# Earlier start of each convolution pass: split first high piece, reordered first-pair rounds, new piece boundaries

A Trainium2 kernel in raw Bass, reviewed for correctness before it was run.

## The reference

~~~python
import numpy as np
import jax
import jax.numpy as jnp
def _softmax(x, axis=-1):
    return jax.nn.softmax(x, axis=axis)
def _gelu(x):
    return jax.nn.gelu(x, approximate=True)
def _silu(x):
    return jax.nn.silu(x)
def _sigmoid(x):
    return jax.nn.sigmoid(x)
def _layernorm(x, axis=-1, eps=1e-05):
    m = jnp.mean(x, axis=axis, keepdims=True)
    v = jnp.var(x, axis=axis, keepdims=True)
    return (x - m) / jnp.sqrt(v + eps)
def _scatter_add(tgt, idx, src, axis=0):
    return tgt.at[idx].add(src)
def _segment_sum(src, seg, n):
    return jax.ops.segment_sum(src, seg, n)
kernel_name = 'mk_conv_preact_d1_conv_nchw128_r2_c775bd'
def setup_inputs(seed: int=0):
    np.random.seed(seed)
    _w = jnp.asarray
    def _rec_inputs():
        import jax
        import jax.numpy as jnp
        _gk = jax.random.key(seed)
        x = -0.0002091 + 1 * jax.random.normal(jax.random.fold_in(_gk, 1), (32, 64, 56, 56), jnp.float32)
        return x
    x = _rec_inputs()
    def _L0_conv_setup():
        import jax, jax.numpy as jnp
        import numpy as np
        from jax import lax
        BN_EPS = 1e-05
        W_BITS = 8
        def quantize_weight(w, bits):
            qmax = 2.0 ** (bits - 1) - 1.0
            scale = jnp.max(jnp.abs(w)) / qmax
            wq = jnp.round(w / scale) * scale
            return w + lax.stop_gradient(wq - w)
        def conv3x3(x, w, b):
            y = lax.conv_general_dilated(x, w, window_strides=(1, 1), padding=((1, 1), (1, 1)), dimension_numbers=('NCHW', 'OIHW', 'NCHW'))
            return y + b[None, :, None, None]
        def batchnorm(x, gamma, beta):
            mu = jnp.mean(x, axis=(0, 2, 3), keepdims=True)
            var = jnp.var(x, axis=(0, 2, 3), keepdims=True)
            xhat = (x - mu) * lax.rsqrt(var + BN_EPS)
            return gamma[None, :, None, None] * xhat + beta[None, :, None, None]
        key = jax.random.key(seed)
        ks = jax.random.split(key, 5)
        N, C, H, W = (32, 64, 56, 56)
        x = jax.random.normal(ks[0], (N, C, H, W), dtype=jnp.float32)
        w1 = jax.random.normal(ks[1], (C, C, 3, 3), dtype=jnp.float32) * 0.05
        b1 = jax.random.normal(ks[2], (C,), dtype=jnp.float32) * 0.01
        w2 = jax.random.normal(ks[3], (C, C, 3, 3), dtype=jnp.float32) * 0.05
        b2 = jax.random.normal(ks[4], (C,), dtype=jnp.float32) * 0.01
        return {'x': x, 'w1': w1, 'b1': b1, 'gamma1': jnp.ones((C,), jnp.float32), 'beta1': jnp.zeros((C,), jnp.float32), 'w2': w2, 'b2': b2, 'gamma2': jnp.ones((C,), jnp.float32), 'beta2': jnp.zeros((C,), jnp.float32)}
    _L0_conv_all = _L0_conv_setup()
    _L0_conv_in = {k: v for k, v in _L0_conv_all.items() if k in ('w1', 'b1', 'gamma1', 'beta1', 'w2', 'b2', 'gamma2', 'beta2')}
    del _L0_conv_all
    return {'x': x, 'L0_conv_w1': _L0_conv_in['w1'], 'L0_conv_b1': _L0_conv_in['b1'], 'L0_conv_gamma1': _L0_conv_in['gamma1'], 'L0_conv_beta1': _L0_conv_in['beta1'], 'L0_conv_w2': _L0_conv_in['w2'], 'L0_conv_b2': _L0_conv_in['b2'], 'L0_conv_gamma2': _L0_conv_in['gamma2'], 'L0_conv_beta2': _L0_conv_in['beta2']}
def reference(x, L0_conv_w1, L0_conv_b1, L0_conv_gamma1, L0_conv_beta1, L0_conv_w2, L0_conv_b2, L0_conv_gamma2, L0_conv_beta2):
    import jax
    import jax.numpy as jnp
    def _L0_conv_ref(x, w1, b1, gamma1, beta1, w2, b2, gamma2, beta2):
        import jax, jax.numpy as jnp
        import numpy as np
        from jax import lax
        BN_EPS = 1e-05
        W_BITS = 8
        def quantize_weight(w, bits):
            qmax = 2.0 ** (bits - 1) - 1.0
            scale = jnp.max(jnp.abs(w)) / qmax
            wq = jnp.round(w / scale) * scale
            return w + lax.stop_gradient(wq - w)
        def conv3x3(x, w, b):
            y = lax.conv_general_dilated(x, w, window_strides=(1, 1), padding=((1, 1), (1, 1)), dimension_numbers=('NCHW', 'OIHW', 'NCHW'))
            return y + b[None, :, None, None]
        def batchnorm(x, gamma, beta):
            mu = jnp.mean(x, axis=(0, 2, 3), keepdims=True)
            var = jnp.var(x, axis=(0, 2, 3), keepdims=True)
            xhat = (x - mu) * lax.rsqrt(var + BN_EPS)
            return gamma[None, :, None, None] * xhat + beta[None, :, None, None]
        identity = x
        out = conv3x3(x, quantize_weight(w1, W_BITS), b1)
        out = jax.nn.relu(batchnorm(out, gamma1, beta1))
        out = conv3x3(out, quantize_weight(w2, W_BITS), b2)
        out = batchnorm(out, gamma2, beta2)
        out = jax.nn.relu(out + identity)
        return out
    def _gn(v, G=32, eps=1e-05):
        B_, C_, H_, W_ = v.shape
        g = v.reshape(B_, G, C_ // G, H_, W_)
        m = jnp.mean(g, axis=(2, 3, 4), keepdims=True)
        s = jnp.var(g, axis=(2, 3, 4), keepdims=True)
        return ((g - m) / jnp.sqrt(s + eps)).reshape(v.shape)
    def _ln_c(v, eps=1e-06):
        m = jnp.mean(v, axis=1, keepdims=True)
        s = jnp.var(v, axis=1, keepdims=True)
        return (v - m) / jnp.sqrt(s + eps)
    def _ln_t(v, eps=1e-05):
        m = jnp.mean(v, axis=-1, keepdims=True)
        s = jnp.var(v, axis=-1, keepdims=True)
        return (v - m) / jnp.sqrt(s + eps)
    def _to_tokens(v):
        B_, C_, H_, W_ = v.shape
        return v.reshape(B_, C_, H_ * W_).transpose(0, 2, 1)
    def _from_tokens(t, like):
        B_, C_, H_, W_ = like.shape
        return t.transpose(0, 2, 1).reshape(B_, C_, H_, W_)
    x = x + _L0_conv_ref(_gn(x), L0_conv_w1, L0_conv_b1, L0_conv_gamma1, L0_conv_beta1, L0_conv_w2, L0_conv_b2, L0_conv_gamma2, L0_conv_beta2)
    return x
_drawn_inputs = setup_inputs
def setup_inputs(seed=0):
    import zlib
    import numpy as np
    out = dict(_drawn_inputs(seed))
    spreads = {'L0_conv_gamma1': (1.0, 0.2),
     'L0_conv_beta1': (0.0, 0.1),
     'L0_conv_gamma2': (1.0, 0.2),
     'L0_conv_beta2': (0.0, 0.1)}
    factors = {}
    for name, (base, spread) in spreads.items():
        noise = np.random.default_rng([zlib.crc32(name.encode()), seed]).standard_normal(out[name].shape)
        drawn = base * np.exp(spread * noise) if base else spread * noise
        out[name] = jnp.asarray(drawn.astype(out[name].dtype))
    for name, factor in factors.items():
        out[name] = (out[name] * factor).astype(out[name].dtype)
    return out
~~~

## The kernel before

This version passed the check below.

Parts that the change does not touch are left out, as marked.

~~~python
from contextlib import ExitStack
import concourse.bass as bass
from concourse import mybir
F32 = mybir.dt.float32
F16 = mybir.dt.float16
BF16 = mybir.dt.bfloat16
U32 = mybir.dt.uint32
ALU = mybir.AluOpType
ACT = mybir.ActivationFunctionType
AX = mybir.AxisListType
P = 128
GN_EPS = 1e-5
BN_EPS = 1e-5
QMAX = 127.0
ROUND = 12582912.0
GN_SCALE = 512.0
GN_GAIN = GN_SCALE * 2.0 ** 0.5
BN_SCALE = 64.0
def conv_block_kernel(nc, x, w1, b1, g1, be1, w2, b2, g2, be2, out):
    NIMG, C, H, W = x.shape
    assert C == 64 and H == 56 and W == 56 and NIMG == 32
    NP = NIMG // 2
    PIX = H * W
    J = H // 2
    KB = J + 1
    AREA = 2 * KB * W
    RB = 7
    CH = RB * W
    NQ = J // RB
    NT = C * 9
    RES = 13
    SPILL = NP - RES
    LEAD = 2
    NJ = 2
    NPC = 5
    BUF = (0, 1, 2, 1)
    GN_CHUNK = 8 * W
    NGN = PIX // GN_CHUNK
    PAIR2 = [*range(SPILL, NP), *range(SPILL)]
    SLOT2 = [t + SPILL if t < RES - SPILL else t - (RES - SPILL) for t in range(NP)]
    IN_PSUM = 1
    AGAIN = (7,)
    RELOADED = {NP - 2: 4, NP - 1: 5}
# ... lines 44 to 47 left out
    FREE = SLOT2[NP - 1]
    TWO_PASS = (0, 4, 5, 6)
    RING = [u for u in range(NP) if u not in TWO_PASS]
    CUTS0 = [0, CH, 2 * CH, 4 * CH, 6 * CH, PIX]
    PARTS0 = len(CUTS0) - 1
    STORES = [PARTS0, 2, 2, 2, 2, 2, 1, 1, 1, 1, 1, 1, 1, 1, 1, 1]
    STRIP = AREA - PIX
    EARLY = RES * STRIP
    IN_STRIPS = 4
    CUTS2 = {u: (0, EARLY if u == IN_STRIPS else PIX // 2, PIX) for u in TWO_PASS}
    ACT_MADE = [*((t, j) for t in range(3) for j in range(1, 4)), (4, None)]
    SUMMED = [(4, 0), (4, 2), (4, 3)] + [(t, q) for t in range(5, 13) for q in (1, 0, 2, 3)] + [(13, 0), (13, 2), (14, 0), (14, 2), (15, 0)]
    BN_PLAN = {4: [(0, 0)], 5: [(0, 1), (0, 2)], 6: [(0, 3), (1, 0)], 7: [(1, 1), (1, 2)], 8: [(1, 3), (2, 0)],
               9: [(2, 1), (2, 2)], 10: [(2, 3), (3, 0)], 11: [(3, 1), (3, 2)], 12: [(3, 3)],
               14: [(4, 1), (13, 1), (13, 3), (14, 1)], 15: [(14, 3), (15, 1), (15, 2), (15, 3)]}
    BN_ORDER = [[r for t in sorted(BN_PLAN) for r in BN_PLAN[t]], [(t, q) for t in range(NP) for q in range(NQ)]]
    BN_GROUPS = ((16, 22, 23, 24), (16, 32, 48, 60, 63, 64))
    assert sorted([*SUMMED, *BN_ORDER[0]]) == BN_ORDER[1]
    SPILL_AT = (6, 8, 10)
    LOAD_BEHIND = {0: (5,), 1: (6,), 2: (7, 8), 3: (9, 10), 4: (11,), 5: (12,)}
    with ExitStack() as ctx:
        def sb(name, shape, dt):
            return ctx.enter_context(nc.sbuf_tensor(name, shape, dt))
        def psum(name, shape, dt):
            return ctx.enter_context(nc.psum_tensor(name, shape, dt))
        def sem(name):
            return ctx.enter_context(nc.semaphore(name))
        y1_spill = nc.dram_tensor("y1_spill", [SPILL, P, AREA], F32, kind="Internal").ap()
        y2_spill = nc.dram_tensor("y2_spill", [SPILL - 1, P, PIX], F32, kind="Internal").ap()
# ... lines 77 to 155 left out
        evac_scale_ready = sem("evac_scale_ready")
        x0_loaded = [sem(f"x0_loaded{n}") for n in range(NGN)]
        x_loaded = [None, *[sem(f"x_loaded{t}") for t in range(1, NP)]]
        gn_tuples = sem("gn_tuples")
        gn_aggregated = sem("gn_aggregated")
        gn_swapped = sem("gn_swapped")
        gn_var_ready = sem("gn_var_ready")
        gn_sd_ready = sem("gn_sd_ready")
        gn_chain = sem("gn_chain")
        gn_pool = sem("gn_pool")
        gn_scale_ready = sem("gn_scale_ready")
        gn_coef_ready = sem("gn_coef_ready")
        act_ready = sem("act_ready")
        direct_act = [sem(f"direct_act{n}") for n in (1, 2)]
        hi_ready = [sem(f"hi_ready{n}") for n in (1, 2)]
        lo_ready = [sem(f"lo_ready{n}") for n in (1, 2)]
        round_done = [sem(f"round_done{n}") for n in (1, 2)]
        evacuated = [sem(f"evacuated{n}") for n in (1, 2)]
        bn_seen = [sem(f"bn_seen{n}") for n in (1, 2)]
        squared = sem("squared")
        half_taken = sem("half_taken")
        half_seen = sem("half_seen")
        bn_step = [sem(f"bn_step{n}") for n in (1, 2)]
        bn_sums = [sem(f"bn_sums{n}") for n in (1, 2)]
        bn_combined = [sem(f"bn_combined{n}") for n in (1, 2)]
        bn_chain = [sem(f"bn_chain{n}") for n in (1, 2)]
        bn_var_ready = [sem(f"bn_var_ready{n}") for n in (1, 2)]
        bn_sd_ready = [sem(f"bn_sd_ready{n}") for n in (1, 2)]
        bn_coef_ready = [sem(f"bn_coef_ready{n}") for n in (1, 2)]
        halo_done = sem("halo_done")
        y1_spilled = [sem(f"y1_spilled{n}") for n in range(SPILL)]
# ... lines 187 to 209 left out
        again_hi1 = sem("again_hi1")
        again_lo1 = sem("again_lo1")
        again_conv1 = sem("again_conv1")
        again_hi2 = sem("again_hi2")
        again_act2 = sem("again_act2")
        again_lo2 = sem("again_lo2")
        again_conv2 = sem("again_conv2")
        stored = [sem(f"stored{u}") for u in range(NP)]
        A1, B1, A2, B2 = bn_w[:, 0, 8:9], bn_w[:, 0, 9:10], bn_w[:, 1, 8:9], bn_w[:, 1, 9:10]
        def pair_view(t, i):
            return t[2 * i:2 * i + 2].rearrange("n c h w -> (n c) (h w)")
        def piece(ap, ph, j):
            flat = lambda a: a.rearrange("p s r w -> p s (r w)")
            if ph == 0:
                v = ap[:, 0:2 * (J - 1) * W].rearrange("p (s r w) -> p s r w", s=2, w=W)
                first, stop = ((0, 10), (10, 17), (17, 24), (24, J - 1))[j]
                return [flat(v[:, :, first:stop])] + ([ap[:, 2 * (J - 1) * W:PIX]] if j == 3 else [])
            v = ap.rearrange("p (s r w) -> p s r w", s=2, w=W)
            first, stop = ((0, 9), (9, 16), (16, 23), (23, KB))[j]
            return [flat(v[:, :, first:stop])]
        def whole(ap, ph):
            return ap[:, 0:PIX] if ph == 0 else ap
        def slot_of(ph, t):
            return slots[:, (t % RES) if ph == 0 else SLOT2[t]]
        first_beta, first_b = (again_w[:, 3 + len(AGAIN) + n:4 + len(AGAIN) + n] for n in range(2))
        def hi_of(t):
            return split[:, t % 2, 0]
        def lo_of(t):
            return split[:, t % 2, 1]
        def round_rows(slot, ph, q):
            if ph == 0:
# ... lines 241 to 256 left out
        def bank_of(ph, t, q, a):
            if (ph, t, q) == (1, NP - 1, NQ - 1):
                return conv_ps[:, NQ - 1, a]
            return conv_ps[:, BUF[q], a]
        def rounds_of(ap, first, stop):
            return ap.rearrange("p (s m) -> p s m", s=2)[:, :, first * CH:stop * CH]
        def banked(ap, u, k):
            if u == IN_PSUM or u in AGAIN:
                return rounds_of(ap, k, k + 1)
# ... lines 266 to 270 left out
        def again_sums1(q):
            return conv_ps[:, 0, :, 0:CH + W] if q == 0 else sums_in(q)
        def again_rows2(ap, q):
            v = ap.rearrange("p (s r m) -> p s r m", s=2, m=W)
            first = 0 if q == 0 else RB * q + 1
            return v[:, :, first:RB * q + RB + 1].rearrange("p s r m -> p s (r m)")
        def half_of(u, k):
            return slice(CUTS2[u][k], CUTS2[u][k + 1])
        def strips(ap):
            return ap.rearrange("p (s m) -> p s m", s=RES)
        def nth(u, k):
# ... lines 282 to 289 left out
        def _(sp):
# ... lines 291 to 297 left out
            for t in range(1, 4):
                load_in_quarters(t)
            sp.wait_ge(round_done[0], 1)
            load_in_quarters(4)
            for t in range(NP):
                s = t % RES
                v = slots[:, s].rearrange("p (s r w) -> p s r w", s=2, w=W)
                sp.wait_ge(evacuated[0], NQ * (t + 1))
                if t >= 1:
                    sp.wait_ge(halo_done, 32 * t)
                sp.dma_start(v[C:P, :, 0, :], v[0:C, :, J, :]).then_inc(halo_done, 16)
                sp.dma_start(v[0:C, :, 0, :], v[C:P, :, 1, :]).then_inc(halo_done, 16)
                for later in LOAD_BEHIND.get(t, ()):
                    if later == RES - 1:
                        sp.wait_ge(lo_ready[0], NQ + 1)
                    load_in_quarters(later)
                if t in SPILL_AT:
# ... lines 315 to 321 left out
            for n in range(SPILL - 1):
                sp.wait_ge(evacuated[1], NQ * (n + 2))
                sp.dma_start(y2_spill[n], slots[:, SLOT2[n + 1], 0:PIX]).then_inc(y2_spilled[n], 16)
            for t in range(SPILL):
                sp.wait_ge(evacuated[1], NQ * (t + SPILL + 1))
                sp.wait_ge(bn_seen[1], NQ * (t + 1))
                if t >= 1:
                    sp.wait_ge(y2_spilled[t - 1], 16)
                sp.dma_start(slots[:, SLOT2[NP - SPILL + t]], y1_spill[t]).then_inc(y1_loaded[t], 16)
            def load(u):
                first = EARLY if u == IN_STRIPS else 0
                sp.dma_start(x3[u][:, first:], pair_view(x, PAIR3[u])[:, first:]).then_inc(x3_loaded[u], 16)
            def wait_stored(u):
                sp.wait_ge(stored[u], 16 * STORES[u])
            def wait_out(u):
                if u in TWO_PASS:
                    sp.wait_ge(two_out, first_two(u) + 2)
                else:
                    sp.wait_ge(ring_out, nth(u, NQ - 1))
            sp.wait_ge(evacuated[1], NQ * (2 * SPILL + 1))
            sp.wait_ge(lo_ready[1], NQ)
            load(7)
# ... lines 344 to 414 left out
        def _(pool):
# ... lines 416 to 438 left out
            STEPS = 7
            for t in range(NJ, NP):
# ... lines 441 to 444 left out
                nc.gpsimd.tensor_tensor(tmp(0), gn_mv[:, m, 0:1], gn_swap[:, m, 0:1], ALU.subtract).then_inc(gn_pool, 1)
                nc.gpsimd.tensor_tensor(gn_sum[:, m, :], gn_mv[:, m, :], gn_swap[:, m, :], ALU.add).then_inc(gn_pool, 1)
                pool.wait_ge(gn_pool, base + 1)
                nc.gpsimd.tensor_scalar(tmp(1), tmp(0), tmp(0), 0.5, ALU.mult, ALU.mult).then_inc(gn_pool, 1)
                pool.wait_ge(gn_pool, base + 3)
                nc.gpsimd.tensor_scalar(tmp(2), gn_sum[:, m, 1:2], tmp(1), 2 * GN_EPS, ALU.add, ALU.add).then_inc(gn_pool, 1)
                pool.wait_ge(gn_pool, base + 4)
                nc.gpsimd.tensor_tensor(tmp(3), tmp(2), neg_half, ALU.pow).then_inc(gn_pool, 1)
                pool.wait_ge(gn_pool, base + 5)
                nc.gpsimd.tensor_scalar(tmp(4), tmp(3), tmp(3), tmp(2), ALU.mult, ALU.mult).then_inc(gn_pool, 1)
                pool.wait_ge(gn_pool, base + 6)
                nc.gpsimd.tensor_scalar(tmp(5), tmp(4), -0.5 * GN_GAIN, 1.5 * GN_GAIN, ALU.mult, ALU.add).then_inc(gn_pool, 1)
                pool.wait_ge(gn_pool, base + 7)
                nc.gpsimd.tensor_tensor(gn_s_all[:, t:t + 1], tmp(5), tmp(3), ALU.mult).then_inc(gn_scale_ready, 1)
                pool.wait_ge(gn_scale_ready, t - NJ + 1)
                nc.gpsimd.tensor_scalar(gn_b_all[:, t:t + 1], gn_s_all[:, t:t + 1], gn_sum[:, m, 0:1], -0.5, ALU.mult,
                                        ALU.mult).then_inc(gn_coef_ready, 1)
            evacuation_scale(1)
            pool.wait_ge(wmat_ready, 2)
            pool.wait_ge(round_done[0], NQ * NP)
            nc.gpsimd.memset(skip_diag, 0.0).then_inc(diag_clear, 1)
            pool.wait_ge(diag_clear, 1)
# ... lines 467 to 486 left out
        def _(sc):
# ... lines 488 to 496 left out
            def wait_source(ph, t):
                if ph == 0:
                    sc.wait_ge(gn_coef_ready, t + 1)
                elif t >= NP - SPILL:
                    sc.wait_ge(y1_loaded[t - (NP - SPILL)], 16)
                else:
                    sc.wait_ge(halo_done, 32 * (PAIR2[t] + 1))
            def hi_whole(ph, t):
                func, bias, scale = affine(ph, t)
                wait_source(ph, t)
                nc.scalar.activation(whole(hi_of(t), ph), whole(slot_of(ph, t), ph), func, bias=bias,
                                     scale=scale).then_inc(hi_ready[ph], NQ)
            def hi_piece(ph, t, j):
                func, bias, scale = affine(ph, t)
                if j == 0:
                    wait_source(ph, t)
                for h, a in zip(piece(hi_of(t), ph, j), piece(slot_of(ph, t), ph, j)):
                    ins = nc.scalar.activation(h, a, func, bias=bias, scale=scale)
                ins.then_inc(hi_ready[ph], 1)
            def hi_and_act(t, j):
                hi_piece(0, t, j)
                func, bias, scale = affine(0, t)
                for a in piece(slot_of(0, t), 0, j):
                    ins = nc.scalar.activation(a, a, func, bias=bias, scale=scale)
                ins.then_inc(act_ready, 1)
            def act_whole(t):
                func, bias, scale = affine(0, t)
                a = whole(slot_of(0, t), 0)
                nc.scalar.activation(a, a, func, bias=bias, scale=scale).then_inc(act_ready, 1)
            def evacuate(ph, t, q):
                sc.wait_ge(round_done[ph], NQ * t + q + 1)
                if ph == 1 and q == 0 and t < 2:
                    if t == 0:
                        sc.wait_ge(hi_ready[1], NQ)
                        sc.wait_ge(direct_act[1], NQ)
                    else:
                        sc.wait_ge(lo_ready[1], 2 * NQ)
                dst = round_rows(slot_of(ph, t), ph, q)
                src, bias, scale = conv_ps[:, BUF[q], :, 0:CH], par[:, 3 * ph:3 * ph + 1], evac_scale[:, ph:ph + 1]
                total = None
                if ph == 0 and (t, q) in SUMMED:
                    n = SUMMED.index((t, q))
                    total = ysums[:, 0, n:n + 1]
                if (ph, t, q) == (0, NP - 1, NQ - 1):
                    nc.scalar.activation(dst[:, 1], src[:, 1], ACT.Identity, bias=bias, scale=scale).then_inc(half_taken, 1)
                    sc.wait_ge(half_seen, 1)
                    dst, src = dst[:, 0], src[:, 0]
                nc.scalar.activation(dst, src, ACT.Identity, bias=bias, scale=scale, accum_out=total).then_inc(evacuated[ph], 1)
            def sum_squares(t, q):
                if (t, q) in SUMMED:
# ... lines 547 to 551 left out
            def weight_round(n):
                sc.wait_ge(inverse_ready, n + 1)
                nc.scalar.activation(wraw[n], wraw[n], ACT.Identity, bias=pos_round,
                                     scale=wstat[0:C, n + 2:n + 3]).then_inc(rounded, 1)
            def weight_quantise(n, first, stop):
                if first == 0:
                    sc.wait_ge(rounded, n + 1)
# ... lines 559 to 722 left out
        def _(dve):
# ... lines 724 to 770 left out
            def conv2_matrix():
                dve.wait_ge(transposed, 2)
                nc.vector.tensor_scalar(wmat[1][:, :, :].rearrange("p t o -> p (t o)"), wt_ps[:, 0:NT], pow2[:, 0:1], None,
                                        ALU.mult).then_inc(wmat_ready, 1)
            def gn_stats(t, first=0, stop=NGN):
                m = t % 2
                if first == 0:
# ... lines 778 to 787 left out
            def gn_aggregate(t):
                m = t % 2
                dve.wait_ge(gn_tuples, t + 1)
                if t >= 2:
                    dve.wait_ge(gn_coef_ready, t - 1)
                nc.vector.bn_aggr(gn_mv[:, m, :], gn_tup[:, m].rearrange("p a b -> p (a b)")).then_inc(gn_aggregated, 1)
                dve.wait_ge(gn_aggregated, t + 1)
                nc.vector.stream_shuffle(gn_swap[:, m, :], gn_mv[:, m, :], [n ^ 1 for n in range(32)]).then_inc(gn_swapped, 1)
            def gn_variance(t):
# ... lines 797 to 801 left out
                gn_step(nc.vector.tensor_scalar(tmp(1), tmp(0), tmp(0), 0.5, ALU.mult, ALU.mult))
                nc.vector.tensor_scalar(tmp(2), gn_sum[:, m, 1:2], tmp(1), 2 * GN_EPS, ALU.add, ALU.add).then_inc(gn_var_ready, 1)
            def gn_coefficients(t):
                m = t % 2
# ... lines 806 to 811 left out
                nc.vector.tensor_scalar(gn_b_all[:, t:t + 1], gn_s_all[:, t:t + 1], gn_sum[:, m, 0:1], -0.5, ALU.mult,
                                        ALU.mult).then_inc(gn_coef_ready, 1)
            acted = [0, 0]
            def apart(ph, t, j):
                return (t < 2 and j == 0) if ph == 0 else t == 0
            def area_of(ph, t, j):
                if apart(ph, t, j):
                    return slots[:, RES - 1] if ph == 0 else xa
                return slot_of(ph, t)
            def act(ph, t, j=None):
                scale, bias = (gn_s_all[:, t:t + 1], gn_b_all[:, t:t + 1]) if ph == 0 else (A1, B1)
                views = lambda ap: [whole(ap, ph)] if j is None else piece(ap, ph, j)
                if not apart(ph, t, j):
                    dve.wait_ge(hi_ready[ph], NQ * t + (NQ if j is None else j + 1))
                elif ph == 0:
                    dve.wait_ge(gn_coef_ready, t + 1)
                for a, s in zip(views(area_of(ph, t, j)), views(slot_of(ph, t))):
                    ins = nc.vector.tensor_scalar(a, s, scale, bias, ALU.mult, ALU.add)
                ins.then_inc(direct_act[ph], 1)
                acted[ph] += 1
            def lo(ph, t, j=None):
                views = lambda ap: [whole(ap, ph)] if j is None else piece(ap, ph, j)
                dve.wait_ge(hi_ready[ph], NQ * t + (NQ if j is None else j + 1))
                made = (t, j) if (t, j) in ACT_MADE else (t, None)
                if ph == 0 and made in ACT_MADE:
                    dve.wait_ge(act_ready, ACT_MADE.index(made) + 1)
                else:
                    dve.wait_ge(direct_act[ph], acted[ph])
                for a, h, l in zip(views(area_of(ph, t, j)), views(hi_of(t)), views(lo_of(t))):
                    if ph == 0:
                        ins = nc.vector.tensor_tensor(l, a, h, ALU.subtract)
                    else:
                        ins = nc.vector.scalar_tensor_tensor(out=l, in0=a, scalar=0.0, in1=h, op0=ALU.max, op1=ALU.subtract)
                ins.then_inc(lo_ready[ph], NQ if j is None else 1)
            def act_and_lo(ph, t, j=None):
                act(ph, t, j)
                lo(ph, t, j)
            bn_steps = [chain(s) for s in bn_step]
            taken = [0, 0]
            def bn_stats(ph, *rounds):
                for t, q in rounds:
# ... lines 853 to 860 left out
                    if raw:
                        dve.wait_ge(round_done[ph], NQ * t + q + 1)
                        dve.wait_ge(evac_scale_ready, ph + 1)
                        rows = [bank_of(ph, t, q, s)[:, 0:CH] for s in range(2)]
                    else:
                        dve.wait_ge(evacuated[ph], NQ * t + q + 1)
                        rows = [round_rows(slot_of(ph, t), ph, q)[:, s] for s in range(2)]
                    for s in range(2):
# ... lines 869 to 874 left out
                    if n + 1 == BN_GROUPS[ph][g]:
                        bn_accumulate(ph, first, n + 1, raw)
            def bn_accumulate(ph, first, stop, raw):
                step = bn_steps[ph]
                mean, second = bn_mv[:, 0:1], bn_mv[:, 1:2]
# ... lines 880 to 890 left out
                nc.vector.scalar_tensor_tensor(out=bn_acc[ph][:, :], in0=bn_mv[:, :], scalar=float(stop - first),
                                               in1=bn_acc[ph][:, :], op0=ALU.mult, op1=ALU.add).then_inc(bn_sums[ph], 1)
                dve.wait_ge(bn_sums[ph], BN_GROUPS[ph].index(stop) + 1)
            def bn_add_summed():
                step = bn_steps[0]
                dve.wait_ge(evacuated[0], NQ * (NP - 1) + 1)
                dve.wait_ge(squared, len(SUMMED))
                step(nc.vector.tensor_reduce(ytotal, ysums, AX.X, ALU.add))
                step(nc.vector.scalar_tensor_tensor(out=bn_acc[0][:, :], in0=ytotal, scalar=0.5 / CH, in1=bn_acc[0][:, :],
                                                    op0=ALU.mult, op1=ALU.add))
            def bn_coefficients(ph):
# ... lines 902 to 915 left out
                if ph == 1:
                    nc.vector.scalar_tensor_tensor(out=first_b, in0=v(8), scalar=neg_mean, in1=first_beta, op0=ALU.mult,
                                                   op1=ALU.add).then_inc(first_shift, 1)
                shift = nc.vector.scalar_tensor_tensor(out=v(9), in0=v(8), scalar=neg_mean, in1=beta, op0=ALU.mult, op1=ALU.add)
                if ph == 0:
                    shift.then_inc(bn_coef_ready[0], 1)
                else:
                    dve.wait_ge(first_shift, 2)
                    y = out_of(0)[:, 0:CUTS0[1]]
                    nc.vector.tensor_scalar(y, y, A2, first_b, ALU.mult, ALU.add).then_inc(first_moved, 1)
                    nc.vector.tensor_scalar(v(10), v(8), evac_scale[:, 1:2], None, ALU.mult)
                    step(shift)
                    nc.vector.tensor_scalar(skip_b[:, :], gn_b_all[:, :], v(9), None, ALU.add).then_inc(skip_coef, 1)
                    dve.wait_ge(skip_coef, 3)
                    nc.vector.tensor_scalar(again_w[:, 2:3], v(8), par[:, 3:4], v(9), ALU.mult, ALU.add).then_inc(again_coef, 1)
                    i = PAIR3[IN_PSUM]
                    nc.vector.tensor_scalar(v(11), v(8), par[:, 3:4], skip_b[:, i:i + 1], ALU.mult, ALU.add).then_inc(last_affine, 1)
            def skip_coefficients():
                for r, u in enumerate(AGAIN):
                    i = PAIR3[u]
                    nc.vector.tensor_copy(again_w[:, 3 + r:4 + r], gn_b_all[:, i:i + 1]).then_inc(again_coef, 1)
                nc.vector.tensor_scalar(again_w[:, 0:1], A1, evac_scale[:, 0:1], None, ALU.mult).then_inc(again_coef, 1)
                nc.vector.tensor_scalar(again_w[:, 1:2], A1, par[:, 0:1], B1, ALU.mult, ALU.add).then_inc(again_coef, 1)
                dve.wait_ge(again_coef, len(AGAIN))
                nc.vector.tensor_scalar(skip_s[:, :], gn_s_all[:, :], 1.0 / GN_SCALE, None, ALU.mult).then_inc(skip_coef, 1)
                nc.vector.tensor_scalar(gn_b_all[:, :], gn_b_all[:, :], 1.0 / GN_SCALE, None, ALU.mult).then_inc(skip_coef, 1)
                dve.wait_ge(skip_coef, 2)
                i = PAIR3[0]
                nc.vector.tensor_tensor(first_beta, bn_affine[:, 1, 1:2], gn_b_all[:, i:i + 1], ALU.add).then_inc(first_shift, 1)
            make_identities()
            for n in range(2):
                setup_step(nc.vector.memset(bn_acc[n][:, :], 0.0))
            gn_stats(0, 0, 4)
            weight_absmax(0)
            gn_stats(0, 4, 6)
            weight_scale(0)
            gn_stats(0, 6, NGN)
            gn_aggregate(0)
            gn_variance(0)
            gn_coefficients(0)
            conv1_matrix()
            act(0, 0, 0)
            lo(0, 0, 0)
            gn_stats(1, 0, 3)
            lo(0, 0, 1)
            gn_stats(1, 3, 5)
            lo(0, 0, 2)
            gn_stats(1, 5, NGN)
            gn_aggregate(1)
            gn_variance(1)
            lo(0, 0, 3)
            gn_coefficients(1)
            act(0, 1, 0)
            gn_stats(2, 0, 3)
            lo(0, 1, 0)
            gn_stats(2, 3, 6)
# ... lines 972 to 1005 left out
                    weight_absmax(1)
                if t == NP - 3:
                    weight_scale(1)
                    power_of_two()
                if t == NP - 1:
                    conv2_matrix()
                    bn_stats(0, *BN_PLAN[t][:-2])
                    bn_add_summed()
                    bn_stats(0, *BN_PLAN[t][-2:])
                else:
                    bn_stats(0, *BN_PLAN.get(t, ()))
                if t + 1 < NP:
                    act_and_lo(0, t + 1)
            bn_coefficients(0)
            dve.wait_ge(bn_coef_ready[0], 1)
            act(1, 0, 0)
            act(1, 0, 1)
            lo(1, 0, 0)
            act(1, 0, 2)
            lo(1, 0, 1)
            act(1, 0, 3)
            lo(1, 0, 2)
            lo(1, 0, 3)
            act_and_lo(1, 1, 0)
            bn_stats(1, (0, 0))
            act_and_lo(1, 1, 1)
            act_and_lo(1, 1, 2)
            bn_stats(1, (0, 1))
            act_and_lo(1, 1, 3)
            bn_stats(1, (0, 2))
            for t in range(1, NP):
# ... lines 1037 to 1047 left out
            def sum_and_add(u, cols, affine_ready, n):
                xs, y = in_two(u, cols)
                dve.wait_ge(affine_ready, n)
                nc.vector.scalar_tensor_tensor(out=y, in0=xs, scalar=skip_s[:, PAIR3[u]:PAIR3[u] + 1], in1=y, op0=ALU.mult,
                                               op1=ALU.add).then_inc(two_summed, 1)
            def relu_and_add(u, cols, n):
                xs, y = in_two(u, cols)
                dve.wait_ge(two_summed, n)
                nc.vector.scalar_tensor_tensor(out=y, in0=y, scalar=0.0, in1=xs, op0=ALU.max, op1=ALU.add).then_inc(two_out, 1)
            def two_pass(u, step):
                k = step // 2
# ... lines 1059 to 1067 left out
            def finish(u, k):
                dve.wait_ge(skip_added, nth(u, k))
                nc.vector.scalar_tensor_tensor(out=banked(out_of(u), u, k), in0=sums_in(k), scalar=0.0, in1=banked(x3[u], u, k),
                                               op0=ALU.max, op1=ALU.add).then_inc(ring_out, 1)
            def again_low1(r):
                dve.wait_ge(again_act1, r + 1)
# ... lines 1074 to 1119 left out
        def _(pe):
# ... lines 1121 to 1127 left out
            def weight_transposes(n):
                for tap in range(9):
                    if tap in (0, 5):
                        pe.wait_ge(quantised, 2 * n + (1 if tap == 0 else 2))
                    for h in range(2):
                        mm = nc.tensor.transpose(wt_ps[C * h:C * h + C, tap * C:tap * C + C], wq[n][:, tap, :], identb)
                mm.then_inc(transposed, 1)
            TAPS = ((1, 1), (1, 0), (1, 2), (0, 1), (0, 0), (0, 2), (2, 1), (2, 0), (2, 2))
            def one_tile(ph, t, n, part, q, a, b, last):
                ky, kx = TAPS[n]
                src = part[C * a:C * a + C, t % 2]
# ... lines 1139 to 1141 left out
                half = b if ph == 0 else a
                r0 = 1 if half == 0 and q == 0 and ky == 0 else 0
                r1 = RB - 1 if half == 1 and q == NQ - 1 and ky == 2 else RB
                if ph == 0:
                    rows = src[:, 0:PIX].rearrange("p (r w) -> p r w", w=W)
                    top = J * b + RB * q + ky - 1
                else:
                    rows = src.rearrange("p (s r w) -> p s r w", s=2, w=W)[:, b]
                    top = RB * q + ky
                    if half == 0 and q == NQ - 1 and ky == 2:
                        nc.tensor.matmul(bank[:, RB - 1, w0:w1], lhs, rows[:, 0, w0 + kx - 1:w1 + kx - 1], start=False, stop=False)
                        r1 = RB - 1
                return nc.tensor.matmul(bank[:, r0:r1, w0:w1], lhs, rows[:, top + r0:top + r1, w0 + kx - 1:w1 + kx - 1],
                                        start=n == 0 and part is hi_all, stop=last)
            hi_all, lo_all = split[:, :, 0], split[:, :, 1]
            def conv(ph, t, pieced=False, after=None):
                for q in range(NQ):
                    if q == 3 and (ph, t) == (1, NP - 1):
                        pe.wait_ge(bn_combined[0], 1)
                    elif q == 3:
                        pe.wait_ge(evacuated[ph], t * NQ + 2)
                    elif t >= 1:
                        pe.wait_ge(evacuated[ph], t * NQ + (-3, 0, -1)[q])
                    earlier = (t, 1) if q == 3 else (t - 1, (0, 3, 2)[q])
                    if ph == 0 and earlier in SUMMED:
                        pe.wait_ge(squared, SUMMED.index(earlier) + 1)
                    for part, ready in ((hi_all, hi_ready), (lo_all, lo_ready)):
                        if pieced:
                            pe.wait_ge(ready[ph], NQ * t + q + 1)
                        elif q == 0:
                            pe.wait_ge(ready[ph], t * NQ + NQ)
                        for n in range(9):
                            for a in range(2):
                                for b in range(2):
                                    mm = one_tile(ph, t, n, part, q, a, b, n == 8 and part is lo_all)
                    mm.then_inc(round_done[ph], 1)
                    if after and q in after:
                        after[q]()
            pe.wait_ge(ident_made, 1)
            pe.wait_ge(consts_set, 7)
            spread_absmax(0)
            keep_warm(1, 10)
            pe.wait_ge(qscale_ready, 1)
            pe.wait_ge(params_loaded, 6 * 16)
            nc.tensor.transpose(params_ps, par_rows[0:6], identf[0:6, 0:6]).then_inc(params_spread, 1)
            weight_transposes(0)
            keep_warm(1, 2)
            pe.wait_ge(wmat_ready, 1)
            for t in range(NPC):
                conv(0, t, True)
            for t in range(NPC, NP - 4):
                conv(0, t)
            conv(0, NP - 4, False, {2: lambda: spread_absmax(1)})
            conv(0, NP - 3)
            conv(0, NP - 2, False, {2: lambda: weight_transposes(1)})
            conv(0, NP - 1)
            def bn_combine(ph):
                pe.wait_ge(averages_made, 8)
                pe.wait_ge(bn_sums[ph], len(BN_GROUPS[ph]) - 1)
                if ph == 1:
                    pe.wait_ge(bn_seen[1], NQ * NP)
                nc.tensor.matmul(combined_ps, bn_avg[:, :], bn_acc[ph][:, :], start=ph == 0, stop=False, skip_group_check=ph == 1)
                pe.wait_ge(bn_sums[ph], len(BN_GROUPS[ph]))
                nc.tensor.matmul(combined_ps, bn_avg[:, :], bn_mv[:, :], start=False, stop=True,
                                 skip_group_check=ph == 1).then_inc(bn_combined[ph], 1)
            pe.wait_ge(evacuated[0], NQ * NP - 3)
            pe.wait_ge(squared, len(SUMMED))
            pe.wait_ge(wmat_ready, 2)
            keep_warm(1, 16)
            bn_combine(0)
            keep_warm(1, 18)
            pe.wait_ge(evacuated[0], NQ * NP)
            conv(1, 0, True)
            conv(1, 1, True)
            for t in range(2, NP):
                conv(1, t)
            bn_combine(1)
            pe.wait_ge(bn_sums[1], len(BN_GROUPS[1]))
            for _ in range(40):
                mm = nc.tensor.matmul(conv_ps[:, NQ - 1, 1, CH + 8:512], wmat[1][:, 0:2, :].rearrange("p t o -> p (t o)"),
                                      wmat[1][:, :, :].rearrange("p t o -> p (t o)")[:, 0:512 - CH - 8], start=False, stop=True,
                                      skip_group_check=True)
            mm.then_inc(kept_warm, 1)
            def add_skip(u):
                pe.wait_ge(skip_diag_ready, 2)
                pe.wait_ge(x3_loaded[u], 16)
                for k in range(NQ):
                    pe.wait_ge(seeded, nth(u, k))
                    xs = banked(x3[u], u, k)
                    for h in range(2):
                        mm = nc.tensor.matmul(sums_in(k)[:, h], skip_diag, xs[:, h], start=False, stop=True, skip_group_check=True)
                    mm.then_inc(skip_added, 1)
            def add_sums(u):
                pe.wait_ge(scale_diag_ready, 2)
                if u in RELOADED:
                    pe.wait_ge(y2_loaded[u - (NP - 2)], 16)
                for k in range(NQ):
                    pe.wait_ge(seeded, nth(u, k))
                    ys = banked(out_of(u), u, k)
                    for h in range(2):
                        mm = nc.tensor.matmul(sums_in(k)[:, h], scale_diag, ys[:, h], start=False, stop=True, skip_group_check=True)
                    mm.then_inc(skip_added, 1)
            def add_parts(r, q):
                pe.wait_ge(part_diag_ready, 2)
                pe.wait_ge(seeded, nth(AGAIN[r], q))
                for h in range(2):
                    for part in range(2):
                        mm = nc.tensor.matmul(sums_in(q)[:, h], part_diag, rounds_of(again1[r][:, part], q, q + 1)[:, h], start=False,
                                              stop=True, skip_group_check=True)
                mm.then_inc(skip_added, 1)
            def again_tile1(r, q, part, n, a, b, last):
                ky, kx = TAPS[n]
# ... lines 1254 to 1284 left out
            def again_round1(r, q):
                pe.wait_ge(again_hi1, r + 1)
                pe.wait_ge(ring_out, nth(3, q))
                for part in range(2):
                    if part == 1:
                        pe.wait_ge(again_lo1, r + 1)
                    for n in range(9):
                        for a in range(2):
                            for b in range(2):
                                mm = again_tile1(r, q, part, n, a, b, n == 8 and part == 1)
                mm.then_inc(again_conv1, 1)
            def again_round2(r, q):
                pe.wait_ge(again_lo2, NQ * r + q + 1)
                for part in range(2):
                    pe.wait_ge((again_hi2, again_lo2)[part], NQ * r + min(q + 2, NQ))
                    for n in range(9):
                        for a in range(2):
                            for b in range(2):
                                mm = again_tile2(r, q, part, n, a, b, n == 8 and part == 1)
                mm.then_inc(again_conv2, 1)
            add_skip(IN_PSUM)
            for u in (2, 3):
# ... lines 1307 to 1316 left out
_INS = ['x', 'L0_conv_w1', 'L0_conv_b1', 'L0_conv_gamma1', 'L0_conv_beta1',
        'L0_conv_w2', 'L0_conv_b2', 'L0_conv_gamma2', 'L0_conv_beta2']
def kernel(**inputs):
# ... lines 1320 to 1325 left out
    for name in _INS:
        a = _np.ascontiguousarray(inputs[name])
        arrays[f"in_{name}_dram"] = a
        args.append(nc.dram_tensor(f"in_{name}_dram", a.shape, _mybir.dt.from_np(a.dtype), kind="ExternalInput").ap())
    shape = inputs["x"].shape
    args.append(nc.dram_tensor("out_0_dram", shape, _mybir.dt.float32, kind="ExternalOutput").ap())
# ... lines 1332 to 1335 left out
~~~

## The change

The change shortens the wait before TensorE starts each of the two convolution passes. The high part of the first piece of pair 0 is shared: ScalarE makes one half and VectorE the other in `first_hi_half`, signalled by a new `first_hi` semaphore. `first_conv` then runs the high taps of rounds 0 and 1 before the low taps of round 0, so the low parts have more time to arrive. The pass-0 pieces are also cut to the rows a round really reads, 9, 16 and 23 instead of 10, 17 and 24.

~~~diff
--- before.py
+++ after.py
@@ -167,8 +167,9 @@
         gn_coef_ready = sem("gn_coef_ready")
         act_ready = sem("act_ready")
         direct_act = [sem(f"direct_act{n}") for n in (1, 2)]
         hi_ready = [sem(f"hi_ready{n}") for n in (1, 2)]
+        first_hi = [sem(f"first_hi{n}") for n in (1, 2)]
         lo_ready = [sem(f"lo_ready{n}") for n in (1, 2)]
         round_done = [sem(f"round_done{n}") for n in (1, 2)]
         evacuated = [sem(f"evacuated{n}") for n in (1, 2)]
         bn_seen = [sem(f"bn_seen{n}") for n in (1, 2)]
@@ -221,9 +222,9 @@
         def piece(ap, ph, j):
             flat = lambda a: a.rearrange("p s r w -> p s (r w)")
             if ph == 0:
                 v = ap[:, 0:2 * (J - 1) * W].rearrange("p (s r w) -> p s r w", s=2, w=W)
-                first, stop = ((0, 10), (10, 17), (17, 24), (24, J - 1))[j]
+                first, stop = ((0, 9), (9, 16), (16, 23), (23, J - 1))[j]
                 return [flat(v[:, :, first:stop])] + ([ap[:, 2 * (J - 1) * W:PIX]] if j == 3 else [])
             v = ap.rearrange("p (s r w) -> p s r w", s=2, w=W)
             first, stop = ((0, 9), (9, 16), (16, 23), (23, KB))[j]
             return [flat(v[:, :, first:stop])]
@@ -510,8 +511,10 @@
                 func, bias, scale = affine(ph, t)
                 if j == 0:
                     wait_source(ph, t)
                 for h, a in zip(piece(hi_of(t), ph, j), piece(slot_of(ph, t), ph, j)):
+                    if (t, j) == (0, 0):
+                        h, a = h[:, 0], a[:, 0]
                     ins = nc.scalar.activation(h, a, func, bias=bias, scale=scale)
                 ins.then_inc(hi_ready[ph], 1)
             def hi_and_act(t, j):
                 hi_piece(0, t, j)
@@ -527,9 +530,9 @@
                 sc.wait_ge(round_done[ph], NQ * t + q + 1)
                 if ph == 1 and q == 0 and t < 2:
                     if t == 0:
                         sc.wait_ge(hi_ready[1], NQ)
-                        sc.wait_ge(direct_act[1], NQ)
+                        sc.wait_ge(direct_act[1], NQ + 1)
                     else:
                         sc.wait_ge(lo_ready[1], 2 * NQ)
                 dst = round_rows(slot_of(ph, t), ph, q)
                 src, bias, scale = conv_ps[:, BUF[q], :, 0:CH], par[:, 3 * ph:3 * ph + 1], evac_scale[:, ph:ph + 1]
@@ -828,9 +831,23 @@
                 for a, s in zip(views(area_of(ph, t, j)), views(slot_of(ph, t))):
                     ins = nc.vector.tensor_scalar(a, s, scale, bias, ALU.mult, ALU.add)
                 ins.then_inc(direct_act[ph], 1)
                 acted[ph] += 1
+            def first_hi_half(ph):
+                halves_of = lambda ap: (piece(ap, ph, 0)[0][:, 0], piece(ap, ph, 0)[0][:, 1])
+                ys, his, areas = halves_of(slot_of(ph, 0)), halves_of(hi_of(0)), halves_of(area_of(ph, 0, 0))
+                if ph == 0:
+                    dve.wait_ge(gn_coef_ready, 1)
+                    nc.vector.tensor_scalar(his[1], ys[1], gn_s_all[:, 0:1], gn_b_all[:, 0:1], ALU.mult, ALU.add).then_inc(first_hi[0], 1)
+                    return
+                nc.vector.tensor_scalar(areas[1], ys[1], A1, B1, ALU.mult, ALU.add).then_inc(direct_act[1], 1)
+                dve.wait_ge(direct_act[1], 1)
+                nc.vector.tensor_scalar(his[1], areas[1], 0.0, None, ALU.max).then_inc(first_hi[1], 1)
+                nc.vector.tensor_scalar(areas[0], ys[0], A1, B1, ALU.mult, ALU.add).then_inc(direct_act[1], 1)
+                acted[1] += 2
             def lo(ph, t, j=None):
+                if (t, j) == (0, 0):
+                    dve.wait_ge(first_hi[ph], 1)
                 views = lambda ap: [whole(ap, ph)] if j is None else piece(ap, ph, j)
                 dve.wait_ge(hi_ready[ph], NQ * t + (NQ if j is None else j + 1))
                 made = (t, j) if (t, j) in ACT_MADE else (t, None)
                 if ph == 0 and made in ACT_MADE:
@@ -952,8 +969,9 @@
             gn_stats(0, 6, NGN)
             gn_aggregate(0)
             gn_variance(0)
             gn_coefficients(0)
+            first_hi_half(0)
             conv1_matrix()
             act(0, 0, 0)
             lo(0, 0, 0)
             gn_stats(1, 0, 3)
@@ -1017,9 +1035,9 @@
                 if t + 1 < NP:
                     act_and_lo(0, t + 1)
             bn_coefficients(0)
             dve.wait_ge(bn_coef_ready[0], 1)
-            act(1, 0, 0)
+            first_hi_half(1)
             act(1, 0, 1)
             lo(1, 0, 0)
             act(1, 0, 2)
             lo(1, 0, 1)
@@ -1153,15 +1171,38 @@
                         r1 = RB - 1
                 return nc.tensor.matmul(bank[:, r0:r1, w0:w1], lhs, rows[:, top + r0:top + r1, w0 + kx - 1:w1 + kx - 1],
                                         start=n == 0 and part is hi_all, stop=last)
             hi_all, lo_all = split[:, :, 0], split[:, :, 1]
+            def taps(ph, t, q, part):
+                for n in range(9):
+                    for a in range(2):
+                        for b in range(2):
+                            mm = one_tile(ph, t, n, part, q, a, b, n == 8 and part is lo_all)
+                return mm
+            def first_conv(ph):
+                def high(q):
+                    if q == 3:
+                        pe.wait_ge(evacuated[ph], 2)
+                    pe.wait_ge(hi_ready[ph], q + 1)
+                    taps(ph, 0, q, hi_all)
+                def low(q):
+                    pe.wait_ge(lo_ready[ph], q + 1)
+                    taps(ph, 0, q, lo_all).then_inc(round_done[ph], 1)
+                pe.wait_ge(first_hi[ph], 1)
+                high(0)
+                high(1)
+                low(0)
+                low(1)
+                for q in (2, 3):
+                    high(q)
+                    low(q)
             def conv(ph, t, pieced=False, after=None):
                 for q in range(NQ):
                     if q == 3 and (ph, t) == (1, NP - 1):
                         pe.wait_ge(bn_combined[0], 1)
                     elif q == 3:
                         pe.wait_ge(evacuated[ph], t * NQ + 2)
-                    elif t >= 1:
+                    else:
                         pe.wait_ge(evacuated[ph], t * NQ + (-3, 0, -1)[q])
                     earlier = (t, 1) if q == 3 else (t - 1, (0, 3, 2)[q])
                     if ph == 0 and earlier in SUMMED:
                         pe.wait_ge(squared, SUMMED.index(earlier) + 1)
@@ -1169,12 +1210,9 @@
                         if pieced:
                             pe.wait_ge(ready[ph], NQ * t + q + 1)
                         elif q == 0:
                             pe.wait_ge(ready[ph], t * NQ + NQ)
-                        for n in range(9):
-                            for a in range(2):
-                                for b in range(2):
-                                    mm = one_tile(ph, t, n, part, q, a, b, n == 8 and part is lo_all)
+                        mm = taps(ph, t, q, part)
                     mm.then_inc(round_done[ph], 1)
                     if after and q in after:
                         after[q]()
             pe.wait_ge(ident_made, 1)
@@ -1186,9 +1224,10 @@
             nc.tensor.transpose(params_ps, par_rows[0:6], identf[0:6, 0:6]).then_inc(params_spread, 1)
             weight_transposes(0)
             keep_warm(1, 2)
             pe.wait_ge(wmat_ready, 1)
-            for t in range(NPC):
+            first_conv(0)
+            for t in range(1, NPC):
                 conv(0, t, True)
             for t in range(NPC, NP - 4):
                 conv(0, t)
             conv(0, NP - 4, False, {2: lambda: spread_absmax(1)})
@@ -1210,9 +1249,9 @@
             keep_warm(1, 16)
             bn_combine(0)
             keep_warm(1, 18)
             pe.wait_ge(evacuated[0], NQ * NP)
-            conv(1, 0, True)
+            first_conv(1)
             conv(1, 1, True)
             for t in range(2, NP):
                 conv(1, t)
             bn_combine(1)
~~~

## The check

The check is the build for the chip, then a run in the instruction-level simulator with its race detector on. The run must end, and the outputs must be finite and agree with the reference within bounds. The ways it can end:

A. it passes
B. a data race: two accesses to the same memory (SBUF, PSUM or DRAM) that nothing orders, a PSUM bank conflict among them
C. a semaphore race: a wait that different increments can meet, or an increment or clear that is not ordered with a wait and can change what the wait sees
D. deadlock or hang: instructions wait on each other for ever, whether the build finds the cycle, the simulator stops, or the run times out
E. NaN or inf turns up in an output or on the way
F. wrong values: finite, but they differ from the reference by more than the check allows
G. a read of memory that was never written or still holds another tile's data, or an access out of bounds
H. the build refuses the kernel: no space, an operand or instruction that the hardware rules do not allow, or a check of the builder such as low-precision accumulation
I. the chip stops the program with an error

## The review, before the run

**Convolution reads under the new cuts (pass 0).** `top = J * b + RB * q + ky - 1` gives round 0 image rows 0..7 and 27..35. Piece 0 now holds 0..8 and 27..35. Round 1 reaches rows 14 and 42, and pieces 0–1 end at 15 and 42. Round 2 reaches 21 and 49, and pieces end at 22 and 49. TensorE's operands are covered.

**Evacuation into the same slot (least trusted).** Pass 0 evacuates into `slot_of(0, t)`, which still holds the normalised input that `lo` reads.
- The halo copies `v[C:P, :, 0, :]` from `v[0:C, :, J, :]` and `v[0:C, :, 0, :]` from `v[C:P, :, 1, :]` show the layout. Each of the two sections has KB = 29 rows, with data in rows 1..28.
- Round q therefore writes flat rows 1+7q..7+7q and 30+7q..36+7q. In the second section that is 30..36, 37..43 and 44..50 for rounds 0, 1 and 2.
- The old pieces ended at flat rows 36, 43 and 50, exactly where those writes end. Completing `lo` piece q freed everything evacuation q overwrites.
- The new pieces end at 35, 42 and 49. Row 36 now belongs to piece 1, row 43 to piece 2 and row 50 to piece 3.

`evacuate(0, t, 0)` waits for `round_done[0]`. TensorE raises it after `lo_ready` for piece 0 only; `first_conv` adds `hi_ready` for piece 1, which says nothing about VectorE's low subtraction. `lo(0, t, 1)` reads row 36 of the slot, because `apart` redirects only j == 0 of pairs 0 and 1. ScalarE's write and VectorE's read of that row have no visible order.

The same holds for row 43 in round 1 and row 50 in round 2, and for each later pair that runs `conv(0, t, True)` with piecewise low parts, pairs 1 and 2 at least. For pair 3, if pieced, VectorE's in-place `act` is exposed too. The special wait in `evacuate` covers `ph == 1` only.

An incidental order could exist for pair 0: if ScalarE runs `hi_piece(0, 1, 0)` first, `gn_coef_ready` ≥ 2 comes after `lo(0, 0, 3)`. For later pairs the coefficients come from Pool after `gn_aggregate`, one event per pair. It would have to follow every later `lo` piece. The ScalarE listing is not fully shown, so this is not excluded.

**first_hi.** One increment per pass. TensorE waits for it before `high(0)`, and `lo` waits at (0, 0). ScalarE's half `h[:, 0]` and VectorE's `his[1]` are disjoint. In pass 0 VectorE reads rows 27..35, which ScalarE's in-place pieces 1–3 do not touch. Safe.

**direct_act[1].** `first_hi_half(1)` increments twice and `act(1, 0, 1..3)` three times, giving 5 = NQ + 1, which matches `evacuate`. `acted[1] += 2` keeps the `lo` waits right. The read of `areas[1]` follows a wait at 1. Safe.

**PSUM.** Rounds 0 and 1 use buffers 0 and 1 with separate bank pairs, so the interleaved groups do not clear each other's bits. The Trainium skill's PSUM page makes the cleared region a bank by quadrant. Round 3 reuses buffer 1 after `evacuated` ≥ 2. `start` still falls on the first high tap and `stop` on the last low tap.

**Deadlock.** Round 0 now completes only after `hi_ready` ≥ 2. ScalarE is expected to make the high pieces before evacuating, so no cycle appears. `conv` is no longer called with t = 0, so the negative wait value is never used.

**Slot 12.** Its load still waits `lo_ready[0]` ≥ NQ + 1, after both redirected areas were read. Safe.

**Numerics.** The low part is computed from the stored high part, so a rounding difference between engines is compensated. In pass 1, `max(area, 0)` matches the low formula.

Chances: A 25%, B 66%, C 2%, D 2%, E 0.5%, F 2.5%, G 1%, H 1%, I 0%.
Forecast: B.

## The result

The version failed with a data race.

~~~text
RaceCondition: Single-core race (core 0)
WRITE(slots) without proper synchronization with prior op READ(slots) which is DVE instruction #44, but this WRITE is only synchronized with DVE instructions through #40.
Prior Instruction I-1292 : DVE TensorTensor wait:S[act_ready]>=1 out=[dt.float16@split_set+3752:[[12992, 128], [1512, 2], [1, 392]]] in=[dt.float32@slots_set+504:[[42224, 128], [1512, 2], [1, 392]], dt.float16@split_set+504:[[12992, 128], [1512, 2], [1, 392]]] op=AluOpType.subtract  update:S[lo_ready1]++1
Current Instruction I-624 : ACT Activation wait:S[round_done1]>=1 out=[dt.float32@slots_set+56:[[42224, 128], [1624, 2], [1, 392]]] in=[dt.float32@conv_ps_set:[[4096, 128], [512, 2], [1, 392]], dt.float32@par_set:[[6, 128], [1, 1]], dt.float32@evac_scale_set:[[2, 128], [1, 1]], 0] func=ActivationFunctionType.Identity  update:S[evacuated1]++1
~~~

## The repair

A later version passed the same check. Against the failing version:

~~~diff
--- before.py
+++ after.py
@@ -217,19 +217,19 @@
         again_conv2 = sem("again_conv2")
         stored = [sem(f"stored{u}") for u in range(NP)]
         A1, B1, A2, B2 = bn_w[:, 0, 8:9], bn_w[:, 0, 9:10], bn_w[:, 1, 8:9], bn_w[:, 1, 9:10]
         def pair_view(t, i):
             return t[2 * i:2 * i + 2].rearrange("n c h w -> (n c) (h w)")
         def piece(ap, ph, j):
             flat = lambda a: a.rearrange("p s r w -> p s (r w)")
             if ph == 0:
                 v = ap[:, 0:2 * (J - 1) * W].rearrange("p (s r w) -> p s r w", s=2, w=W)
-                first, stop = ((0, 9), (9, 16), (16, 23), (23, J - 1))[j]
+                first, stop = ((0, 10), (10, 17), (17, 24), (24, J - 1))[j]
                 return [flat(v[:, :, first:stop])] + ([ap[:, 2 * (J - 1) * W:PIX]] if j == 3 else [])
             v = ap.rearrange("p (s r w) -> p s r w", s=2, w=W)
             first, stop = ((0, 9), (9, 16), (16, 23), (23, KB))[j]
             return [flat(v[:, :, first:stop])]
         def whole(ap, ph):
             return ap[:, 0:PIX] if ph == 0 else ap
         def slot_of(ph, t):
             return slots[:, (t % RES) if ph == 0 else SLOT2[t]]
         first_beta, first_b = (again_w[:, 3 + len(AGAIN) + n:4 + len(AGAIN) + n] for n in range(2))
~~~

## Why

**The fault.** The changed cuts in `piece` for `ph == 0` end the second section of each of pieces 0 to 2 one row before the last row that the evacuation of the same round overwrites:

`first, stop = ((0, 9), (9, 16), (16, 23), (23, J - 1))[j]`

**The read in the message.** It starts at slots+504 with pattern [1512, 2], [1, 392].
- 504 = 9·56, 1512 = 27·56 and 392 = 7·56, so it covers flat rows 9..15 and 36..42.
- It subtracts into split+3752, which is 3248 (AREA) + 504.
- It waits for `act_ready` ≥ 1, and (0, 1) is the first entry of `ACT_MADE`.
- This is therefore `lo(0, 0, 1)`.

**The write in the message.** It starts at slots+56 with [1624, 2], [1, 392] and waits for `round_done1` ≥ 1. 1624 = 29·56, so it covers rows 1..7 and 30..36. This is `evacuate(0, 0, 0)`.

**The overlap.** The second section of the read begins at 504 + 1512 = 2016. The second section of the write ends at 56 + 1624 + 391 = 2071. The shared elements 2016..2071 are exactly row 36.

**Why nothing orders the two.**
- TensorE raises `round_done` to 1 after `low(0)`, which waits for `lo_ready` ≥ 1, that is, for `lo(0, 0, 0)` only.
- `high(1)` comes before it in `first_conv`, but waits for `hi_ready` ≥ 2. ScalarE raises that, and it says nothing about VectorE's subtraction of piece 1.
- On VectorE, `gn_stats(1, 0, 3)` stands between `lo(0, 0, 0)` and `lo(0, 0, 1)`. The message's #40 and #44 fit three statistics instructions between them. That body is partly left out, so this count is an inference.

**Why the earlier cuts were safe.** With the first cut at 10, piece 0 covers rows 0..9 and 27..36. The `lo_ready` increment for piece 0 then covers every row that round 0 overwrites. The cuts at 17 and 24 likewise put rows 43 and 50 in pieces 1 and 2, whose low parts rounds 1 and 2 wait for. The new cuts are enough for the rows TensorE reads, but a piece's completion also released slot rows to ScalarE's evacuation.

**The repair.** It is one line, restoring `((0, 10), (10, 17), (17, 24), (24, J - 1))`. Row 36 goes back to piece 0, so the existing chain of `lo_ready`, `low(0)`, `round_done` and evacuation orders its last VectorE read before the overwrite. This cures the race: the conflicting addresses become disjoint from the unfinished piece, and no wait is weakened.

**What has nothing to do with it.** `first_hi`, `first_hi_half`, `first_conv`, `taps` and the `NQ + 1` wait all stay in the version that passed, so none of them is faulty under this check. The reordering did not create the race either: the earlier `conv` also finished round 0 without waiting for `lo_ready` above 1. The new cuts with the old order would leave the same gap (not run).

**What is not settled.** The tool printed only one conflict. By the same arithmetic round 1 meets piece 2 at row 43 and round 2 meets piece 3 at row 50. Later pairs done in pieces have the same overlap, but whether any of those is reported depends on waits elsewhere (not run).

## On a chip

It could do harm: the code has no semaphore between the two accesses, and the Trainium skill's architecture overview calls unsynchronised concurrent access to one memory a real hazard between engines. If ScalarE wrote first, `lo` would subtract the high part from a convolution output in row 36 and feed a wrong low part to the matmuls. Whether the timing would ever let the write come first is not shown.

## The review in hindsight

The review named the cause, the exact pair of accesses and the letter. The deciding step was to work out the write's rows as well as TensorE's reads: "Row 36 now belongs to piece 1, row 43 to piece 2 and row 50 to piece 3." It then followed `round_done` back to `lo_ready` for piece 0, and set aside `hi_ready` ≥ 2 because it "says nothing about VectorE's low subtraction". The report shows that overlap in `lo(0, 0, 1)` against `evacuate(0, 0, 0)`.

One reservation proved unnecessary: "An incidental order could exist for pair 0". The tool found the write synchronised with VectorE only through #40, before the read at #44, so no such order held. The review had marked this as open. The items it closed (`first_hi`, `direct_act[1]`, the interleaved PSUM rounds, deadlock) agree with the repaired version, which keeps all of them and passes.

## What to carry to other kernels

When the boundaries of a piecewise pipeline move, check them against every consumer of the piece's completion signal, including the writer that later reuses the source buffer. A cut that suffices for the rows a matmul reads can still be one row short of the rows its result overwrites. Work out both address ranges in one layout, here pieces whose two sections start 27 rows apart against evacuations whose two sections start 29 rows apart, and trace the overwriting wait back to the exact instruction it covers. A signal from another engine for the next piece does not by itself show that this engine has finished reading it.
